# A change to a kernel

A Trainium2 kernel in raw Bass for eight cores. Each change is traced through the code before it is run; then its result is given, and at the end why.

## The kernel

This version passes the check below. Parts that the changes do not touch are left out, as marked.

~~~python
import numpy as np
import ml_dtypes
import concourse.bass as bass
import concourse.mybir as mybir
from concourse.bass_utils import run_bass_kernel_spmd
from contextlib import ExitStack
F32 = mybir.dt.float32
I32 = mybir.dt.int32
BF16 = mybir.dt.bfloat16
AF = mybir.ActivationFunctionType
ALU = mybir.AluOpType
AX = mybir.AxisListType
# ... lines 13 to 15 left out
NP = H // 2
# ... lines 17 to 88 left out
        a_l=rows(np.asarray(inp["L0_ffn_a"], f32)),
    )
SEMS = (
    "ld_small", "ld_buv", "ld_wdkv", "ld_wdq", "ld_wkr", "ld_wk", "ld_wuv", "ld_wq", "ld_tail",
    "ld_ht0", "ld_ht1", "ld_ht2", "ld_ht3", "ld_tabk0", "ld_tabk1", "ld_h0", "ld_tabq", "st_cq0", "st_cq1",
    "st_rk0", "st_rk1",
    "ld_krot0", "ld_krot1", "ld_cq", "st_rqa", "st_rqc",
    "ld_qr0", "ld_qr1", "ld_qr2", "ld_qr3", "ld_qr4", "ld_qr5", "ld_qr6", "ld_qr7",
    "st_sum0", "st_sum1", "ld_sum0", "ld_sum1", "st_rec", "ld_rec", "st_wo", "st_wf", "ld_wj0", "ld_wj1", "st_max", "ld_max",
    "ld_wo0", "ld_wo1", "ld_wo2", "ld_wo3", "ld_wf0", "ld_wf1", "ld_wf2", "ld_wf3", "ld_wfk",
    "ld_x0", "ld_x1", "st_x0", "st_x1", "st_out0", "st_out1",
    "ld_xe0", "ld_xe1", "ld_xe2", "ld_xe3", "st_end",
    "d_z", "d_me", "d_x", "d_u", "d_p",
    "init", "zb_zero", "zero_done", "a_pad", "x1b_done",
# ... lines 103 to 109 stand in the diff
    NQT = S // 512
    NKC = S // 128
    NSP = S // 512
    NPAIR = NQT * NP
    NPASS = 2 * NPAIR
    UPP = NKC // 2
    NU = NPASS * UPP
    AP = UPP - 1
    NACT = NPASS * AP
    NBURST = NU // 2
    TU = 2 * NP * UPP
    LAST = NQT - 1
    nc = bass.Bass("TRN2", target_bir_lowering=False, dynamic_dma_scratch_size=8192)
    dr = {}
# ... lines 124 to 167 left out
    bpad_sb = sbt("bpad_sb", [128, 1024], BF16)
# ... lines 169 to 179 left out
    rbc = sbt("rbc", [128, 512], F32)
# ... lines 181 to 183 left out
    de_sb = sbt("de_sb", [128, 512], F32)
# ... lines 185 to 201 left out
    PS = nc.alloc_psum_tensor("PS", [128, 4096], F32)
    PSb = PS.ap().bitcast(BF16)
    def bank(b):
        return PS[:, 512 * b:512 * (b + 1)]
# ... lines 206 to 212 left out
    def osb_tok(qt, sub, c):
        o = 4096 * (qt % 2) + 512 * c + 128 * sub
        return osb[:, o:o + 128]
    def osb_sub(qt, sub):
        o = 4096 * (qt % 2)
        return osb[:, o:o + 4096].rearrange("p (c t) -> p c t", t=512)[
            :, :, 128 * sub:128 * (sub + 1)]
# ... lines 220 to 223 left out
    ckv_sb = (Psb[:, 3072:3584], Psb[:, 3584:4096])
    cqst = (x1b[:, 0:512], x1b[:, 512:1024])
    rbcb = rbc.ap().bitcast(BF16)
    krs = rbcb[:, 512:1024]
    v_last = 1024 * (NKC - 4)
    kra = (Vsb[:, v_last:v_last + 512], rbcb[:, 0:512])
    krc = (Vsb[:, v_last + 512:v_last + 1024], pvc.ap().bitcast(BF16)[:, 0:512])
    rec = de_sb[:, 0:256]
    deb, dmb = de_sb.ap().bitcast(BF16), dm_sb.ap().bitcast(BF16)
    kcos = (deb[:, 0:512], deb[:, 512:1024])
    ksin = (dmb[:, 0:512], dmb[:, 512:1024])
    def ht_total(s):
        return 32 * (s // 4 + 1) - (16 if s % 4 == 0 else 0)
    def cq_stores(s):
# ... lines 238 to 243 stand in the diff
    zbe = [Vsb[:, 4096 + 128 * i:4096 + 128 * (i + 1)] for i in range(4)]
    wfk_at = LAST * TU + 2 * UPP * 8192 // S
    xe_at = LAST * TU + 2 * UPP * 16384 // S
    act_units = [g for g in range(NU) if g % UPP != DR]
    act_no = {g: a for a, g in enumerate(act_units)}
    pairs = []
    for P in range(NPASS):
        own = [g for g in act_units if g // UPP == P] + [P * UPP + DR]
        pairs += [(own[k], own[k + 1]) for k in range(0, UPP, 2)]
    burst_of = {g: b for b, pair in enumerate(pairs) for g in pair}
    q0_at = [(s, k) for s in range(2 if NSP > 4 else 1, NSP + 1)
             for k in ((0, 2) if NSP > 4 else (0, 2, 4))][:10]
    q0_steps = [("qr", 0, 0), ("qr", 0, 1)] + [("qp", 0, p) for p in range(NP)]
    events = []
    def at(tile, t, st):
        events.append((tile * TU + t * TU / 256, len(events), st))
    when_q7 = 4
    for T in range(NQT):
# ... lines 262 to 289 left out
        for lo, st in seq:
# ... lines 291 to 293 left out
            while u < lo * TU / 256 or credit < cost or ended:
                u += 2
                credit = min(credit, 1.0) + {3: 2.0, 5: 1.0, 7: 1.0}.get(u * TU // 256 % UPP, 1.75)
# ... lines 297 to 299 left out
            when[st] = u * 256 / TU
# ... lines 301 to 336 left out
    n_misc = 0
    for k in range(2):
        misc_no["qr", 0, k] = n_misc
        n_misc += 1
    for p in range(NP):
        misc_no["qp", 0, p] = n_misc
        n_misc += 1
    for tm, _, st in events:
        bg_at.setdefault(min(int(tm), NU - 1), []).append(st)
    for g in sorted(bg_at):
        for st in bg_at[g]:
            if st[0] in ("qr", "qp", "tr", "z") or (st[0], st[-1]) in (("o", 8), ("f", 8)):
                misc_no[st] = n_misc
                n_misc += 1
# ... lines 351 to 356 left out
    for P in range(NPASS):
        for k, off in enumerate((3, 4, 5)):
            ps_at.setdefault(min((P + 1) * UPP + off, NU), []).append((P, k))
    for P in range(NPAIR):
        for k, off in enumerate((10, 10, 11, 24)):
            pr_at.setdefault(min((P + 1) * 2 * UPP + off, NU), []).append((P, k))
    d_at = {}
    for P in range(NPASS):
        for off, k in ((1, "z"), (2, "m0"), (3, "e0"), (5, "u0"), (5, "x0"), (6, "p0"),
                       (7, "m1"), (8, "e1"), (9, "u1"), (9, "x1"), (10, "p1")):
            d_at.setdefault(P * UPP + DR + off, []).append((P, k))
    with ExitStack() as ctx:
        sem = {n: ctx.enter_context(nc.semaphore(n)) for n in SEMS}
# ... lines 370 to 386 left out
        def _(sp):
# ... lines 388 to 394 left out
            def q_step(st):
                qt, par = st[1], st[1] % 2
                tau = 512 * qt
                if st[0] == "ql":
                    if qt:
                        sp.wait_ge(st_cq[par], 16 * cq_stores(qt))
                        sp.wait_ge(sem["mm_misc"], misc_no["qp", qt - 1, 7] + 1)
                        sp.wait_ge(sem["rope_q"], 5 * qt)
# ... lines 403 to 408 left out
                if st[0] == "rs":
                    sp.wait_ge(sem["ev_misc"], misc_no["qr", qt, 1] + 1)
                    sp.dma_start(out=rotq_scr[128:256, 512 * par:512 * (par + 1)],
                                 in_=qrc[:, :]).then_inc(sem["st_rqc"], 16)
                    sp.wait_ge(sem["rope_q"], 5 * qt + 5)
                    sp.dma_start(out=rotq_scr[0:128, 512 * par:512 * (par + 1)],
                                 in_=qra[:, :]).then_inc(sem["st_rqa"], 16)
                if st[0] == "qs":
# ... lines 417 to 419 left out
                    sp.wait_ge(sem["ev_misc"], misc_no["qp", qt, p] + 1)
# ... lines 421 to 440 left out
            for s in range(NSP):
# ... lines 442 to 445 left out
                sp.wait_ge(sem["rope_k"], 5 * s + 5)
# ... lines 447 to 452 left out
                    sp.dma_start(out=cq_scr[:, tau:tau + 512], in_=cqst[s % 2]
                                 ).then_inc(st_cq[s % 2], 16)
                    rot_load(s - 1)
                if s == 0:
                    q_step(("ql", 0))
                if s == 3:
                    q_step(("rs", 0))
                if s >= 4:
                    for p in range(NP):
                        if q0_at[2 + p][0] == s - 1 or (s == 4 and q0_at[2 + p][0] < s - 1):
                            q_step(("qs", 0, p))
            rot_load(NSP - 1)
            for p in range(NP):
                if q0_at[2 + p][0] >= NSP - 1 or NSP == 4:
# ... lines 467 to 472 stand in the diff
                        sp.wait_ge(ld_sum[hq], 32 * (P // 2))
                    sp.dma_start(out=sum_scr[hq:hq + 1, :].rearrange("o (j q) -> (o j) q", q=256),
                                 in_=de_sb[0:128:32, 0:256]).then_inc(st_sum[hq], 16)
                if k == 2:
                    sp.wait_ge(st_sum[hq], 16 * (P // 2 + 1))
                    if P >= 2:
                        sp.wait_ge(sem["st_rec"], 16 * (P // 2))
                    src = sum_scr[hq:hq + 1, :].rearrange("o (k h c e) -> o k h c e", k=2, h=2, e=8)
                    for hh in range(2):
                        r0 = 64 * hh + 32 * hq
                        sp.dma_start(out=rg[r0:r0 + 32, :].rearrange("p (k e) -> p k e", e=8),
# ... lines 484 to 489 stand in the diff
                        sp.wait_ge(sem["ld_rec"], 32 * P)
                    sp.dma_start(out=rec_scr[0:1, :].rearrange("o (p e) -> (o p) e", e=8),
                                 in_=rg[:, 0:8]).then_inc(sem["st_rec"], 16)
                if k == 2:
                    sp.wait_ge(sem["st_rec"], 16 * (P + 1))
                    if P:
                        sp.wait_ge(sem["nrm_done"], P)
                    for hh in range(2):
                        sp.dma_start(out=rbc[64 * hh:64 * (hh + 1), :],
                                     in_=rec_scr[0:1, 512 * hh:512 * (hh + 1)].partition_broadcast(64)
                                     ).then_inc(sem["ld_rec"], 16)
            def tail_step(st):
                if st[0] == "xl":
                    qt, ph, sub = st[1:]
# ... lines 504 to 506 left out
                    elif (n - 2) % 8 < 4:
# ... lines 508 to 517 left out
                if st[0] == "ap":
                    qt, ph, sub = st[1:]
                    n = ln_no(qt, ph, sub)
                    sp.wait_ge(sem["ln_dve"], 4 * n + 4)
# ... lines 522 to 532 left out
                if st[0] == "wl":
# ... lines 534 to 536 left out
                    elif j >= 2:
# ... lines 538 to 554 left out
            for g in range(NU + 1):
# ... lines 556 to 564 left out
                if g == wfk_at:
                    sp.wait_ge(sem["s_done"], wfk_at)
                    for c in range(4):
                        sp.wait_ge(sem["st_wf"], 128)
                        sp.dma_start(out=wfk[:, 2048 * c:2048 * (c + 1)],
                                     in_=wf_p[:, 2048 * c:2048 * (c + 1)]
                                     ).then_inc(sem["ld_wfk"], 16)
                if g == xe_at:
                    sp.wait_ge(sem["s_done"], xe_at)
                    for i in range(4):
                        sp.dma_start(out=XE[i], in_=dr["h"][512 * LAST + 128 * i:
                                                            512 * LAST + 128 * (i + 1), :]
                                     ).then_inc(ld_xe[i], 16)
            for i in range(4):
                for hf in range(2):
                    sp.wait_ge(sem["fin_e"], 2 * i + hf + 1)
                    sp.dma_start(out=out_d[512 * LAST + 128 * i:512 * LAST + 128 * (i + 1),
                                           512 * hf:512 * (hf + 1)],
                                 in_=XE[i][:, 512 * hf:512 * (hf + 1)]).then_inc(sem["st_end"], 16)
            sp.wait_ge(st_out[0], 16 * 2 * LAST)
            sp.wait_ge(st_out[1], 16 * 2 * LAST)
            sp.wait_ge(sem["st_end"], 16 * 8)
        @block.gpsimd
        def _(gp):
# ... lines 589 to 612 left out
            gp.memset(mone_sb[:, :], -1.0).then_inc(sem["mone_set"], 1)
# ... lines 614 to 627 left out
            gp.dma_start(out=bpad_sb[:, :], in_=dr["bpad"]).then_inc(sem["ld_tail"], 16)
            def tail_step(st):
                if st[0] == "la":
# ... lines 631 to 633 left out
                    gp.wait_ge(sem["ln_dve"], 4 * n + 3)
# ... lines 635 to 639 left out
                if st[0] == "ap" and st[2] == 1:
                    qt, ph, sub = st[1:]
                    n = ln_no(qt, ph, sub)
                    gp.wait_ge(sem["ln_dve"], 4 * n + 4)
                    if n == 0:
                        gp.wait_ge(sem["st_wf"], 128)
                    elif sub:
# ... lines 647 to 653 left out
                        gp.wait_ge(sem["mm_cq"], NSP)
                        gp.dma_start(
                            out=wbuf[:, 2048 * c:2048 * (c + 1)].rearrange("p (j k) -> p j k", k=1024),
                            in_=dr["W_o"][256 * c:256 * (c + 1), :].rearrange("(j p) k -> p j k", p=128)
                        ).then_inc(ld_wo[c], 16)
                    else:
                        gp.wait_ge(sem["mm_misc"], misc_no["f", qt, 3, 1, 8] + 1)
                        gp.dma_start(out=wbuf[:, 2048 * c:2048 * (c + 1)],
                                     in_=wo_p[:, 2048 * c:2048 * (c + 1)]).then_inc(ld_wo[c], 16)
                if st[0] == "wf":
                    qt, c = st[1:]
                    gp.wait_ge(sem["st_wf"], 128)
                    gp.wait_ge(sem["st_wo"], 64)
                    gp.wait_ge(sem["mm_misc"], misc_no["o", qt, 3, 1, 8] + 1)
# ... lines 668 to 674 stand in the diff
                        gp.wait_ge(sem["st_rec"], 16 * P)
                    else:
                        gp.wait_ge(sem["mone_set"], 1)
                    gp.tensor_tensor(rg[:, 0:8], rg[:, 0:8], rg[:, 8:16], op=ALU.add
                                     ).then_inc(sem["sum_add"], 1)
                    gp.wait_ge(sem["sum_add"], P + 1)
                    gp.tensor_tensor(rg[:, 0:8], rg[:, 0:8], mone_sb[:, :], op=ALU.pow
                                     ).then_inc(sem["rec_done"], 1)
            for g in range(NU + 1):
                for P, k in pr_at.get(g, ()):
# ... lines 685 to 690 stand in the diff
            gp.memset(Vsb[32:33, 4096:4608], 1.0).then_inc(sem["init"], 1)
        @block.tensor
        def _(pe):
            def cols_mm(out, w, x, start, stop):
                for j in range(4):
                    m = pe.matmul(out[32 * j:32 * (j + 1), :], w[:, 32 * j:32 * (j + 1)], x,
                                  start=start, stop=stop)
                return m
            def q_mm(qt, out, w):
                if qt:
                    return cols_mm(out, w, cq_sb[:, :], True, True)
                return pe.matmul(out, w, cq_sb[:, :])
            def q_step(st):
                qt = st[1]
                n = misc_no[st]
                out = bank(7) if qt else bank(1)
                if st[0] == "qr":
# ... lines 708 to 713 left out
                    if n:
                        pe.wait_ge(sem["ev_misc"], n)
                    q_mm(qt, out, wqr_sb[:, 128 * blk:128 * (blk + 1)]
                         ).then_inc(sem["mm_misc"], 1)
                if st[0] == "qp":
                    p = st[2]
                    pe.wait_ge(sem["ev_misc"], n)
                    q_mm(qt, out, wq_sb[:, 128 * p:128 * (p + 1)]
                         ).then_inc(sem["mm_misc"], 1)
            def ckv_mm(s):
# ... lines 724 to 730 left out
                for c in range(8):
                    if s == 0 and c == 4:
                        pe.wait_ge(ld_ht[0], ht_total(0))
                    m = pe.matmul(bank(0), wdkv_sb[:, 128 * c:128 * (c + 1)],
                                  hT[:, 512 * c:512 * (c + 1)], start=(c == 0), stop=(c == 7))
                m.then_inc(sem["mm_ckv"], 1)
            def kr_cq_mm(s, n):
                hT, c = hTb[s % 4], n % 8
                if n < 16:
# ... lines 740 to 744 left out
                    m = pe.matmul(bank(2 + blk),
# ... lines 746 to 749 left out
                else:
                    if n == 16 and s == 0:
                        pe.wait_ge(sem["ld_wdq"], 16)
                    if n == 16 and s:
                        pe.wait_ge(sem["ev_cq"], s)
                        done = sum(1 for a, _ in q0_at if a <= s)
                        pe.wait_ge(sem["ev_misc"], done)
                    m = pe.matmul(bank(1), wdq_sb[:, 128 * c:128 * (c + 1)],
# ... lines 758 to 760 left out
            def kv_mm(s, k):
# ... lines 762 to 769 left out
                pe.matmul(bank(4 + k % 2), wk_sb[:, 128 * k:128 * (k + 1)], ckv
                          ).then_inc(sem["mm_kn"], 1)
                i, half = k // 2, k % 2
                if 8 * s + k >= 2:
                    pe.wait_ge(sem["ev_v"], 8 * s + k - 1)
                pe.matmul(bank(6 + half), ckv[:, 128 * i:128 * (i + 1)],
# ... lines 776 to 788 left out
            def tail_step(st):
                qt = st[1]
                if st[0] == "o":
                    sub, half, c = st[2:]
                    if c == 0:
                        pe.wait_ge(sem["ev_misc"], misc_of(st))
                    if sub == 0 and half == 0 and c < 8:
                        pe.wait_ge(sem["nrm_done"], NP * qt + c + 1)
                        if c % 2 == 0:
                            pe.wait_ge(ld_wo[c // 2], 16 * (qt + 1))
                    if c < 8:
                        cols_mm(bank(7), osb_tok(qt, sub, c),
                                wbuf[:, 1024 * c + 512 * half:1024 * c + 512 * (half + 1)],
                                c == 0, False)
                    else:
                        if qt == 0 and sub == 0 and half == 0:
                            pe.wait_ge(sem["ld_tail"], 32)
                        cols_mm(bank(7), sel_sb[:, :], bpad_sb[:, 512 * half:512 * (half + 1)],
                                False, True).then_inc(sem["mm_misc"], 1)
                if st[0] == "tr":
                    sub = st[2]
                    pe.wait_ge(sem["ev_misc"], misc_no[st])
                    pe.wait_ge(sem["x1b_done"], 4 * qt + sub + 1)
                    for c in range(8):
                        for j in range(4):
                            t = pe.transpose(
                                PSb[32 * j:32 * (j + 1), 7168 + 128 * c:7168 + 128 * (c + 1)],
                                x1b[:, 128 * c + 32 * j:128 * c + 32 * (j + 1)], ident_sb[:, :])
                    t.then_inc(sem["mm_misc"], 1)
                if st[0] == "z":
                    sub = st[2]
                    pe.wait_ge(sem["ev_misc"], misc_no[st])
# ... lines 821 to 823 left out
                    for c in range(8):
                        m = pe.matmul(PS[0:32, 3584:3712], a_sb[:, 16 * c:16 * c + 32],
                                      osb_tok(qt, sub, c), start=(c == 0), stop=(c == 7))
                    m.then_inc(sem["mm_misc"], 1)
                if st[0] == "f":
                    sub, half, c = st[2:]
                    if c == 0:
                        pe.wait_ge(sem["ev_misc"], misc_of(st))
                    if sub == 0 and half == 0 and c % 2 == 0 and c < 8:
                        pe.wait_ge(ld_wf[c // 2], 16 * (qt + 1))
                    if c < 8:
                        cols_mm(bank(7), osb_tok(qt, sub, c),
                                wbuf[:, 1024 * c + 512 * half:1024 * c + 512 * (half + 1)],
                                c == 0, False)
                    else:
                        cols_mm(bank(7), zb_sb[:, :], bpad_sb[:, 512 * half:512 * (half + 1)],
                                False, True).then_inc(sem["mm_misc"], 1)
            def scores(g):
                P, r = g // UPP, g % UPP
                qt, p, hq = P // (2 * NP), P // 2 % NP, P % 2
                b0 = 1024 * (g % 3)
                if g == 0:
# ... lines 846 to 848 left out
                    pe.wait_ge(sem["ev_misc"], 10)
# ... lines 850 to 855 left out
                if g >= 3:
                    if (g - 3) % UPP != DR:
                        pe.wait_ge(sem["exp_done"], act_no[g - 3] + 1)
                    else:
                        pe.wait_ge(sem["d_z"], (g - 3) // UPP + 1)
                if r == 0 and hq == 0:
                    pe.wait_ge(ld_qr[p], 32 * (qt + 1))
                q0 = 512 * p + 256 * hq
                for kk in range(2):
                    k0 = S * p + 128 * (2 * r + kk)
                    for hh in range(2):
                        rows = slice(64 * hh, 64 * (hh + 1))
                        o0 = b0 + 512 * hh + 256 * kk
                        m = pe.matmul(PS[:, o0:o0 + 256], Ksb[rows, k0:k0 + 128],
                                      Qsb[rows, q0:q0 + 256], tile_position=(64 * hh, 0))
                m.then_inc(sem["s_done"], 1)
            def burst(c):
                x, y = pairs[c - 2]
                P = x // UPP
                p = P // 2 % NP
                first, last = (c - 2) % (UPP // 2) == 0, (c - 1) % (UPP // 2) == 0
                if c == 2:
                    pe.wait_ge(sem["zero_done"], 1)
                    pe.wait_ge(sem["ev_kn"], 8 * NSP)
                    pe.wait_ge(sem["ev_v"], 8 * NSP)
                    pe.wait_ge(sem["init"], 4)
                if first and P:
                    pe.wait_ge(sem["den_done"], P)
                    pe.wait_ge(sem["pvc_done"], P)
                pe.wait_ge(sem["exp_done"], act_no[x] + 1)
                work = [(x % UPP, Psb, 1024 * (act_no[x] % 5))]
# ... lines 887 to 889 left out
                else:
                    pe.wait_ge(sem["exp_done"], act_no[y] + 1)
                    work.append((y % UPP, Psb, 1024 * (act_no[y] % 5)))
                if first:
                    for j in range(4):
                        pe.matmul(PS[32 * j:32 * (j + 1), 3072:3584], zero_sb[:, :],
                                  ones_sb[:, 0:1].broadcast_to([128, 512]), start=True, stop=False)
                for n, (r, src, p0) in enumerate(work):
                    for kk in range(2):
                        for j in range(4):
                            v0 = 1024 * (2 * r + kk) + 128 * p + 32 * j
                            m0 = p0 + 512 * (j // 2) + 256 * kk
                            pe.matmul(PS[32 * j:32 * (j + 1), 3072:3328], Vsb[:, v0:v0 + 32],
                                      src[:, m0:m0 + 256], start=False, stop=False)
                for n, (r, src, p0) in enumerate(work):
                    for j in range(4):
                        m0 = p0 + 512 * (j % 2) + 256 * (j // 2)
# ... lines 907 to 912 stand in the diff
                    scores(2 * c + 1)
                if c >= 2:
                    burst(c)
                for st in bg_at.get(2 * c, []) + bg_at.get(2 * c + 1, []):
                    if st[0] in ("qr", "qp"):
# ... lines 918 to 923 stand in the diff
                                 start=False, stop=(c == 7))
            def out_bias(i, half):
                pe.matmul(bank(2 * i + half), sel_sb[:, :], bpad_sb[:, 512 * half:512 * (half + 1)],
                          start=True, stop=False)
# ... lines 928 to 934 stand in the diff
            for i, half in early:
# ... lines 936 to 941 stand in the diff
                    if (i, half) not in early:
                        out_bias(i, half)
                    for c in range(7 if (i, half) in early else 0, 8):
                        m = out_mm(i, half, c)
                    m.then_inc(sem["mm_oe"], 1)
            def turn(i):
                pe.wait_ge(sem["x1b_e"], i + 1)
                pe.wait_ge(sem["add_e"], 2 * i + 2)
                for c in range(8):
                    t = pe.transpose(PSb[:, 2048 * i + 128 * c:2048 * i + 128 * (c + 1)],
                                     x1be[i][:, 128 * c:128 * (c + 1)], ident_sb[:, :])
                t.then_inc(sem["tr_e"], 1)
            def lora(i):
                b0 = 1024 * i + 512
                pe.wait_ge(sem["x1t_e"], i + 1)
                for c in range(8):
# ... lines 958 to 983 stand in the diff
                if s >= 2:
                    act.wait_ge(st_rk[s % 2], 32 * (s // 2))
                act.wait_ge(sem["mm_kr"], 2 * s + blk + 1)
                act.activation((krc if blk else kra)[s % 2], bank(2 + blk), AF.Identity,
                               bias=bkr_sb[:, blk:blk + 1]).then_inc(sem["ev_kr"], 1)
            for s in range(NSP + 1):
                if s == 0:
                    act.wait_ge(sem["ld_small"], 32)
                if s < NSP:
                    act.wait_ge(sem["mm_ckv"], s + 1)
                    if s >= 2:
                        act.wait_ge(sem["mm_v"], 8 * (s - 1))
                    act.activation(ckv_sb[s % 2], bank(0), AF.Identity, bias=bdkv_sb[:, 0:1]
                                   ).then_inc(sem["ev_ckv"], 1)
                for k in range(8):
                    if s:
                        t0 = S * k + 512 * (s - 1)
                        act.wait_ge(sem["mm_kn"], 8 * (s - 1) + k + 1)
                        act.activation(Ksb[:, t0:t0 + 512], bank(4 + k % 2), AF.Identity,
                                       bias=bkc_sb[:, k:k + 1]).then_inc(sem["ev_kn"], 1)
# ... lines 1004 to 1007 left out
                if s < NSP:
# ... lines 1009 to 1011 left out
                    act.activation(cqst[s % 2] if s else cq_sb[:, :], bank(1), AF.Identity,
                                   bias=bdq_sb[:, 0:1]).then_inc(sem["ev_cq"], 1)
            for a, g in enumerate(act_units):
                act.wait_ge(sem["s_done"], g + 1)
                if a >= 5:
                    act.wait_ge(sem["pv_done"], burst_of[act_units[a - 5]] + 1)
                if a == 2:
                    act.wait_ge(sem["ev_v"], 8 * NSP)
                act.activation(Psb[:, 1024 * (a % 5):1024 * (a % 5 + 1)],
                               PS[:, 1024 * (g % 3):1024 * (g % 3 + 1)],
                               AF.Exp, scale=ESCALE).then_inc(sem["exp_done"], 1)
            cell = [wjs[:, 32 * i:32 * (i + 1)] for i in range(4)]
            def inv_std(i, ph):
                c0 = 16 * ph
                n = 4 * ph + i
                act.wait_ge(sem["mv_e"], n + 1)
                act.activation(cell[i][:, c0 + 14:c0 + 15], cell[i][:, c0 + 13:c0 + 14], AF.Ln,
                               bias=eps_sb[:, 0:1]).then_inc(sem["lnr_e"], 1)
# ... lines 1030 to 1047 stand in the diff
                for hf in range(2):
                    act.activation(XE[i][:, 512 * hf:512 * (hf + 1)],
                                   XE[i][:, 512 * hf:512 * (hf + 1)], AF.Identity,
                                   bias=cell[i][:, 30:31], scale=cell[i][:, 31:32]
                                   ).then_inc(sem["fin_e"], 1)
        @block.vector
        def _(dve):
            def rot_swap(a, sw, name):
                dve.tensor_copy(sw[0:64, :], a[64:128, :]).then_inc(sem[name], 1)
                dve.tensor_copy(sw[64:128, :], a[0:64, :]).then_inc(sem[name], 1)
            def rot_mult(a, sw, cos, sin, name, n0):
                dve.wait_ge(sem[name], n0 + 2)
                dve.tensor_tensor(a, a, cos, op=ALU.mult).then_inc(sem[name], 1)
                dve.tensor_tensor(sw, sw, sin, op=ALU.mult).then_inc(sem[name], 1)
            def rot_add(a, sw, name, n0):
                dve.wait_ge(sem[name], n0 + 4)
                dve.tensor_tensor(a, a, sw, op=ALU.add).then_inc(sem[name], 1)
            def q_step(st):
                qt = st[1]
                if st[0] == "qr":
# ... lines 1068 to 1073 left out
                    dve.tensor_scalar((qrc if blk else qra)[:, :], bank(7 if qt else 1), bqr_sb[:, blk:blk + 1],
                                      QSCALE, op0=ALU.add, op1=ALU.mult).then_inc(sem["ev_misc"], 1)
                if st[0] == "rope":
                    k = st[2]
                    if k == 0:
                        dve.wait_ge(sem["ld_tabq"], 32 * (qt + 1))
                        dve.wait_ge(sem["ev_misc"], misc_no["qr", qt, 0] + 1)
                        if qt:
                            dve.wait_ge(sem["rope_q"], 5 * qt)
                        dve.tensor_copy(qrs[0:64, :], qra[64:128, :]).then_inc(sem["rope_q"], 1)
                    if k == 1:
                        dve.tensor_copy(qrs[64:128, :], qra[0:64, :]).then_inc(sem["rope_q"], 1)
                    if k == 2:
                        dve.wait_ge(sem["rope_q"], 5 * qt + 2)
                        dve.tensor_tensor(qra[:, :], qra[:, :], cos_sb[:, :], op=ALU.mult
                                          ).then_inc(sem["rope_q"], 1)
                    if k == 3:
                        dve.tensor_tensor(qrs[:, :], qrs[:, :], sin_sb[:, :], op=ALU.mult
                                          ).then_inc(sem["rope_q"], 1)
                    if k == 4:
                        rot_add(qra[:, :], qrs[:, :], "rope_q", 5 * qt)
                if st[0] == "qp":
                    p = st[2]
                    dve.wait_ge(sem["mm_misc"], misc_no[st] + 1)
                    if qt:
                        dve.wait_ge(sem["s_done"], ((qt - 1) * NP + p + 1) * 2 * UPP)
                    dve.tensor_scalar(Qsb[:, 512 * p:512 * (p + 1)], bank(7 if qt else 1), bqc_sb[:, p:p + 1],
                                      QSCALE, op0=ALU.add, op1=ALU.mult).then_inc(sem["ev_misc"], 1)
            def v_evac(s, k):
# ... lines 1103 to 1109 left out
                dve.tensor_tensor(Vsb[:, v0:v0 + 512], bank(6 + half),
                                  buv_sb[:, 512 * half:512 * (half + 1)], op=ALU.add
                                  ).then_inc(sem["ev_v"], 1)
            for s in range(NSP + 1):
                a, n0 = kra[s % 2], 5 * s
                for k in range(8):
# ... lines 1116 to 1119 left out
                    if s < NSP and k == 3:
                        dve.wait_ge(sem["ev_kr"], 2 * s + 1)
                        if s:
                            dve.wait_ge(sem["rope_k"], n0)
                        rot_swap(a, krs, "rope_k")
                    if s < NSP and k == 4:
                        dve.wait_ge(ld_tabk[s % 2], 32 * (s // 2 + 1))
                        rot_mult(a, krs, kcos[s % 2], ksin[s % 2], "rope_k", n0)
                    if s < NSP and k == 5:
                        rot_add(a, krs, "rope_k", n0)
                    if s == q0_at[1][0] and k == 7:
                        for i in range(5):
                            q_step(("rope", 0, i))
            def pass_step(P, k):
# ... lines 1134 to 1150 stand in the diff
                    for hq in range(2):
                        c0, n = (0, 2) if P % 3 == 0 else (256, 2) if P % 3 == 2 else (512 * (1 - hq), 1)
                        if n == 1 or hq == 0:
                            m = dve.tensor_tensor(osb_pair(qt, p)[:, 256 * hq:256 * (hq + n)], pvc[:, c0:c0 + 256 * n],
                                                  rbc[:, 256 * hq:256 * (hq + n)], op=ALU.mult)
                    m.then_inc(sem["nrm_done"], 1)
            def d_step(P, k):
                if k == "z":
                    g = P * UPP + DR
                    dve.wait_ge(sem["s_done"], g + 1)
                    if P:
                        dve.wait_ge(sem["d_p"], 2 * P)
                    dve.tensor_scalar(dz_i[:, :], PS[:, 1024 * (g % 3):1024 * (g % 3 + 1)], EBIAS, 0.0,
                                      op0=ALU.add, op1=ALU.max).then_inc(sem["d_z"], 1)
                    return
                half = int(k[1])
                n = 2 * P + half
                dz_h, dzi_h = dz_sb[:, 512 * half:512 * (half + 1)], dz_i[:, 512 * half:512 * (half + 1)]
                if k[0] == "m":
                    dve.wait_ge(sem["d_z"], P + 1)
                    if n:
                        dve.wait_ge(sem["d_p"], n)
# ... lines 1173 to 1179 stand in the diff
                if k[0] == "u":
                    dve.wait_ge(sem["d_me"], 2 * n + 1)
                    dve.scalar_tensor_tensor(dm_sb[:, :], dm_sb[:, :], P2_BETA, dm_sb[:, :],
                                             op0=ALU.add, op1=ALU.mult).then_inc(sem["d_u"], 1)
                if k[0] == "x":
                    dve.wait_ge(sem["d_me"], 2 * n + 2)
                    dve.scalar_tensor_tensor(dz_h, de_sb[:, :], P2_ROOT, dz_h, op0=ALU.mult,
                                             op1=ALU.add).then_inc(sem["d_x"], 1)
                if k[0] == "p":
                    dve.wait_ge(sem["d_u"], n + 1)
                    dve.wait_ge(sem["d_x"], n + 1)
                    if P:
                        dve.wait_ge(sem["pv_done"], NBURST // NPASS * P)
                    dve.scalar_tensor_tensor(dP_sb[:, 512 * half:512 * (half + 1)], dm_sb[:, :], P2_GAMMA,
                                             dz_h, op0=ALU.add, op1=ALU.mult
                                             ).then_inc(sem["d_p"], 1)
            def stats(n, half):
                dve.wait_ge(sem["ln_dve"], 4 * n + half)
                dve.bn_stats(bns[:, 6 * half:6 * (half + 1)], Xh(n, half)).then_inc(sem["ln_dve"], 1)
                if half:
                    dve.wait_ge(sem["ln_dve"], 4 * n + 2)
                    dve.bn_aggr(mv[:, :], bns[:, :]).then_inc(sem["ln_dve"], 1)
            def tail_step(st):
                if (st[0], st[-1]) in (("o", 8), ("f", 8)):
# ... lines 1204 to 1208 left out
                    dve.tensor_tensor(Xh(n, half), bank(7), Xh(n, half), op=ALU.add
                                      ).then_inc(sem["ev_misc"], 1)
                if st[0] == "st":
                    qt, ph, sub, half = st[1:]
                    dve.wait_ge(sem["ev_misc"], misc_of(("of"[ph - 1], qt, sub, half)) + 1)
                    stats(ln_no(qt, ph, sub), half)
                if st[0] == "ap":
                    n = ln_no(*st[1:])
                    dve.wait_ge(sem["ln_rstd"], 2 * n + 2)
                    dve.tensor_scalar(Xt(n), Xt(n), mv[:, 0:1], rstd[:, 0:1], op0=ALU.subtract,
                                      op1=ALU.mult).then_inc(sem["ln_dve"], 1)
                if st[0] == "tr":
                    qt, sub = st[1:]
                    dve.wait_ge(sem["mm_misc"], misc_no[st] + 1)
                    dve.tensor_copy(osb_sub(qt, sub),
                                    PSb[:, 7168:8192].rearrange("p (c t) -> p c t", t=128)
                                    ).then_inc(sem["ev_misc"], 1)
                if st[0] == "z":
# ... lines 1227 to 1230 left out
                    dve.tensor_copy(zb_sb[0:16, :], PS[0:16, 3584:3712]).then_inc(sem["ev_misc"], 1)
# ... lines 1232 to 1246 left out
                        if j == 8:
                            dve.wait_ge(st_cq[0], 16 * cq_stores(NSP - 2))
                            dve.wait_ge(st_cq[1], 16 * cq_stores(NSP - 1))
                        else:
                            dve.wait_ge(sem["st_wf"], 16 * (j - 8))
                        dve.tensor_scalar(x1b[:, :], Xt(j), MAGIC, scl[:, 1:2], op0=ALU.subtract,
                                          op1=ALU.mult).then_inc(sem["wqz"], 1)
                if st[0] == "ws":
                    dve.wait_ge(sem["ld_max"], 16)
                    dve.tensor_reduce(scl[:, 0:1], wjs[:, :], axis=AX.X, op=ALU.max
                                      ).then_inc(sem["wscl"], 1)
                    dve.wait_ge(sem["wscl"], 2)
                    dve.tensor_scalar(scl[:, 1:2], scl[:, 0:1], float(np.float32(1.0 / 7.0)), None,
                                      op0=ALU.mult).then_inc(sem["wscl"], 1)
                    dve.wait_ge(sem["wscl"], 3)
                    dve.reciprocal(scl[:, 2:3], scl[:, 1:2]).then_inc(sem["wscl"], 1)
            for g in range(NU + 1):
                for P, k in d_at.get(g, ()):
                    d_step(P, k)
                for P, k in ps_at.get(g, ()):
                    pass_step(P, k)
                for P, k in pr_at.get(g, ()):
                    pair_step(P, k)
                for st in bg_at.get(g, ()):
                    if st[0] in ("qr", "qp", "rope"):
                        q_step(st)
                    else:
                        tail_step(st)
            cell = [wjs[:, 32 * i:32 * (i + 1)] for i in range(4)]
            def add_stats(i, ph):
                c0 = 16 * ph
                for half in range(2):
                    n = 8 * ph + 2 * i + half
                    hs = slice(512 * half, 512 * (half + 1))
                    dve.wait_ge(sem["mm_fe" if ph else "mm_oe"], 2 * i + half + 1)
# ... lines 1282 to 1285 left out
                    dve.tensor_tensor(XE[i][:, hs], bank(2 * i + half), XE[i][:, hs], op=ALU.add
                                      ).then_inc(sem["add_e"], 1)
                    dve.wait_ge(sem["add_e"], add_no[ph, i, half] + 1)
                    dve.bn_stats(cell[i][:, c0 + 6 * half:c0 + 6 * (half + 1)], XE[i][:, hs]
                                 ).then_inc(sem["bn_e"], 1)
                dve.wait_ge(sem["bn_e"], 2 * (4 * ph + i) + 2)
                dve.bn_aggr(cell[i][:, c0 + 12:c0 + 14], cell[i][:, c0:c0 + 12]
                            ).then_inc(sem["mv_e"], 1)
            add_no = {}
            def neg_mean(i, ph):
                c0 = 16 * ph
                n = 4 * ph + i
                dve.wait_ge(sem["lnr_e"], 2 * n + 2)
                dve.wait_ge(sem["mv_e"], n + 1)
                dve.tensor_scalar(cell[i][:, c0 + 14:c0 + 15], cell[i][:, c0 + 12:c0 + 13],
                                  cell[i][:, c0 + 15:c0 + 16], -1.0, op0=ALU.mult, op1=ALU.mult
                                  ).then_inc(sem["nb_e"], 1)
            def norm1(i):
                dve.wait_ge(sem["x1b_e"], i + 1)
                dve.tensor_scalar(XE[i], XE[i], cell[i][:, 12:13], cell[i][:, 15:16],
                                  op0=ALU.subtract, op1=ALU.mult).then_inc(sem["x1_e"], 1)
            def z_copy(i):
                dve.wait_ge(sem["mm_ze"], i + 1)
                if i == 0:
                    dve.wait_ge(sem["init"], 5)
# ... lines 1311 to 1319 stand in the diff
                    for half in range(2):
                        add_no[st[2], st[1], half] = n_add
                        n_add += 1
            for st in order:
                if st[0] == "a":
                    add_stats(st[1], st[2])
                if st[0] == "b":
                    neg_mean(st[1], st[2])
                if st[0] == "n":
                    norm1(st[1])
                if st[0] == "z":
                    z_copy(st[1])
    return nc
def kernel(**inputs):
    h_all = np.asarray(inputs["L0_attn_h"], np.float32)
    B, S, _ = h_all.shape
# ... lines 1336 to 1348 left out
~~~

## The check

Each version is built for the chip and then run in the instruction-level simulator with its race detector on. The run must end, and the outputs must be finite and agree with the reference within bounds. A version can fail by a data race, a semaphore race, a deadlock, NaN or inf, wrong values, a read of memory that it has not written, or a refusal by the build. The simulator fills memory that was never written with NaN and refuses most reads of bytes that still belong to an earlier tile.

## Change 1, to the kernel above

~~~diff
--- before.py
+++ after.py
@@ -103,7 +103,7 @@
     "mm_ckv", "mm_cq", "mm_kr", "mm_kn", "mm_v", "s_done", "pv_done", "mm_misc",
     "mm_oe", "tr_e", "mm_ze", "mm_fe",
     "ev_ckv", "ev_cq", "ev_kr", "ev_kn", "exp_done", "ln_rstd", "x1b_e", "x1t_e", "fin_e", "lnr_e",
-    "rope_k", "ev_v", "rope_q", "ev_misc", "den_done", "pvc_done", "sum_add", "mone_set", "rec_done", "nrm_done", "ln_dve",
+    "rope_k", "ev_v", "rope_q", "ev_misc", "den_done", "pvc_done", "sum_add", "mone_set", "sel_s", "mm_se", "rec_e", "rec_done", "nrm_done", "ln_dve",
     "wj_free", "wq1", "wqz", "wscl", "add_e", "bn_e", "mv_e", "x1_e", "z_e", "nb_e",
 )
 def build_program(S):
@@ -238,6 +238,8 @@
         return s // 2 if s % 2 == 0 else s // 2 + 1
     dz_i, dm_i, de_i = (t.ap().bitcast(I32) for t in (dz_sb, dm_sb, de_sb))
     KsbF = Ksb.ap().bitcast(F32)
+    selS = KsbF[:, 8192:8320]
+    sel_at = LAST * TU + 2 * UPP * 5
     wfk = Ksb[:, 0:8192]
     XE = [KsbF[:, 4096 + 1024 * i:4096 + 1024 * (i + 1)] for i in range(4)]
     x1be = [Vsb[:, 1024 * i:1024 * (i + 1)] for i in range(4)]
@@ -467,6 +469,8 @@
                     q_step(("qs", 0, p))
             def pass_step(P, k):
                 hq = P % 2
+                if P >= NPASS - 2:
+                    return
                 if k == 1:
                     sp.wait_ge(sem["den_done"], P + 1)
                     if P >= 2:
@@ -484,6 +488,8 @@
                                      in_=src[:, :, hh].rearrange("o k c e -> (o c) k e")
                                      ).then_inc(ld_sum[hq], 16)
             def pair_step(P, k):
+                if P == NPAIR - 1:
+                    return
                 if k == 1:
                     sp.wait_ge(sem["rec_done"], P + 1)
                     if P:
@@ -668,7 +674,7 @@
                     gp.dma_start(out=wbuf[:, 2048 * c:2048 * (c + 1)],
                                  in_=wf_p[:, 2048 * c:2048 * (c + 1)]).then_inc(ld_wf[c], 16)
             def pair_step(P, k):
-                if k == 0:
+                if k == 0 and P < NPAIR - 1:
                     for hq in range(2):
                         gp.wait_ge(ld_sum[hq], 32 * (P + 1))
                     if P:
@@ -685,6 +691,13 @@
                     pair_step(P, k)
                 for st in bg_at.get(g, ()):
                     tail_step(st)
+            gp.wait_ge(sem["s_done"], sel_at)
+            gp.memset(selS, 0.0).then_inc(sem["sel_s"], 1)
+            gp.wait_ge(sem["sel_s"], 1)
+            for k in range(4):
+                gp.memset(KsbF[32 * k:32 * k + 1, 8192 + 64 * (k % 2):8256 + 64 * (k % 2)], 1.0
+                          ).then_inc(sem["sel_s"], 1)
+                gp.wait_ge(sem["sel_s"], k + 2)
             gp.wait_ge(sem["pv_done"], NBURST)
             gp.memset(Vsb[:, 4096:4608], 0.0).then_inc(sem["zb_zero"], 1)
             gp.wait_ge(sem["zb_zero"], 5)
@@ -907,6 +920,13 @@
                         m = pe.matmul(PS[32 * j:32 * (j + 1), 3328:3584], ones_sb[:, :],
                                       src[:, m0:m0 + 256], start=False, stop=last and n == 1)
                 m.then_inc(sem["pv_done"], 1)
+            def spread(hq):
+                pe.wait_ge(sem["den_done"], NPASS - 1 + hq)
+                if hq == 0:
+                    pe.wait_ge(sem["ev_misc"], n_misc)
+                    pe.wait_ge(sem["sel_s"], 5)
+                pe.matmul(PS[:, 3584 + 256 * hq:3840 + 256 * hq], selS, de_sb[:, 0:256],
+                          start=True, stop=True).then_inc(sem["mm_se"], 1)
             for c in range(NU // 2 + 2):
                 if 2 * c < NU:
                     scores(2 * c)
@@ -918,6 +938,8 @@
                         q_step(st)
                     else:
                         tail_step(st)
+                if c == (NPASS - 1) * UPP // 2 + 2:
+                    spread(0)
             def out_mm(i, half, c):
                 return pe.matmul(bank(2 * i + half), osb_tok(LAST, i, c),
                                  wbuf[:, 1024 * c + 512 * half:1024 * c + 512 * (half + 1)],
@@ -928,7 +950,7 @@
             pe.wait_ge(sem["exp_done"], NACT)
             pe.wait_ge(sem["d_z"], NPASS)
             pe.wait_ge(sem["ev_misc"], n_misc)
-            early = [(0, 0), (0, 1), (1, 0), (1, 1), (2, 0), (2, 1), (3, 1)]
+            early = [(0, 0), (0, 1)]
             pe.wait_ge(sem["nrm_done"], NPAIR - 1)
             for c in range(4):
                 pe.wait_ge(ld_wo[c], 16 * (LAST + 1))
@@ -936,6 +958,8 @@
                 out_bias(i, half)
                 for c in range(7):
                     out_mm(i, half, c)
+                if (i, half) == (0, 0):
+                    spread(1)
             pe.wait_ge(sem["nrm_done"], NPAIR)
             for i in range(4):
                 for half in range(2):
@@ -958,26 +982,28 @@
                     m = pe.matmul(PS[0:16, b0:b0 + 128], a_sb[:, 16 * c:16 * (c + 1)],
                                   osb_tok(LAST, i, c), start=(c == 0), stop=(c == 7))
                 m.then_inc(sem["mm_ze"], 1)
-            def ffn(i):
-                if i == 0:
+            def ffn(i, half):
+                if i == 0 and half == 0:
                     pe.wait_ge(sem["ld_wfk"], 64)
-                for half in range(2):
-                    if half:
-                        pe.wait_ge(sem["z_e"], i + 1)
-                    for c in range(8):
-                        pe.matmul(bank(2 * i + half), osb_tok(LAST, i, c),
-                                  wfk[:, 1024 * c + 512 * half:1024 * c + 512 * (half + 1)],
-                                  start=(c == 0), stop=False)
-                    if half == 0:
-                        pe.wait_ge(sem["z_e"], i + 1)
-                    pe.matmul(bank(2 * i + half), zbe[i], bpad_sb[:, 512 * half:512 * (half + 1)],
-                              start=False, stop=True).then_inc(sem["mm_fe"], 1)
-            for i in range(5):
-                if i < 4:
-                    turn(i)
-                    lora(i)
-                if i >= 1:
-                    ffn(i - 1)
+                if half:
+                    pe.wait_ge(sem["z_e"], i + 1)
+                for c in range(8):
+                    pe.matmul(bank(2 * i + half), osb_tok(LAST, i, c),
+                              wfk[:, 1024 * c + 512 * half:1024 * c + 512 * (half + 1)],
+                              start=(c == 0), stop=False)
+                if half == 0:
+                    pe.wait_ge(sem["z_e"], i + 1)
+                pe.matmul(bank(2 * i + half), zbe[i], bpad_sb[:, 512 * half:512 * (half + 1)],
+                          start=False, stop=True).then_inc(sem["mm_fe"], 1)
+            turn(0)
+            lora(0)
+            for i in range(4):
+                ffn(i, 0)
+                if i < 3:
+                    turn(i + 1)
+                ffn(i, 1)
+                if i < 3:
+                    lora(i + 1)
         @block.scalar
         def _(act):
             def kr_evac(s, blk):
@@ -1030,18 +1056,16 @@
                 act.wait_ge(sem["lnr_e"], 2 * n + 1)
                 act.activation(cell[i][:, c0 + 15:c0 + 16], cell[i][:, c0 + 14:c0 + 15], AF.Exp,
                                scale=-0.5).then_inc(sem["lnr_e"], 1)
-            for i in range(5):
-                if i < 4:
-                    inv_std(i, 0)
-                    act.wait_ge(sem["nb_e"], i + 1)
-                    act.activation(x1be[i], XE[i], AF.Identity, bias=cell[i][:, 14:15],
-                                   scale=cell[i][:, 15:16]).then_inc(sem["x1b_e"], 1)
-                if i >= 1:
-                    act.wait_ge(sem["tr_e"], i)
-                    act.activation(osb_sub(LAST, i - 1),
-                                   PSb[:, 2048 * (i - 1):2048 * (i - 1) + 1024].rearrange(
-                                       "p (c t) -> p c t", t=128), AF.Copy
-                                   ).then_inc(sem["x1t_e"], 1)
+            for i in range(4):
+                inv_std(i, 0)
+                act.wait_ge(sem["nb_e"], i + 1)
+                act.activation(x1be[i], XE[i], AF.Identity, bias=cell[i][:, 14:15],
+                               scale=cell[i][:, 15:16]).then_inc(sem["x1b_e"], 1)
+                act.wait_ge(sem["tr_e"], i + 1)
+                act.activation(osb_sub(LAST, i),
+                               PSb[:, 2048 * i:2048 * i + 1024].rearrange(
+                                   "p (c t) -> p c t", t=128), AF.Copy
+                               ).then_inc(sem["x1t_e"], 1)
             for i in range(4):
                 inv_std(i, 1)
                 act.wait_ge(sem["nb_e"], 4 + i + 1)
@@ -1134,17 +1158,27 @@
                 hq = P % 2
                 if k == 0:
                     dve.wait_ge(sem["pv_done"], NBURST // NPASS * (P + 1))
-                    if P:
+                    if P and P < NPASS - 1:
                         dve.wait_ge(st_sum[1 - hq], 16 * ((P + 1) // 2))
                     dve.tensor_copy(rec, PS[:, 3328:3584]).then_inc(sem["den_done"], 1)
                     if P >= 3:
                         dve.wait_ge(sem["nrm_done"], (P - 3) // 2 + 1)
                     dve.tensor_copy(pvc[:, 256 * (P % 3):256 * (P % 3 + 1)], PS[:, 3072:3328]
                                     ).then_inc(sem["pvc_done"], 1)
+            def spread_rec(hq):
+                dve.wait_ge(sem["mm_se"], hq + 1)
+                dve.wait_ge(sem["nrm_done"], NPAIR - 1)
+                dve.reciprocal(rbc[:, 256 * hq:256 * (hq + 1)], PS[:, 3584 + 256 * hq:3840 + 256 * hq]
+                               ).then_inc(sem["rec_e"], 1)
             def pair_step(P, k):
                 qt, p = P // NP, P % NP
+                if k == 3 and P == NPAIR - 1:
+                    for hq in range(2):
+                        spread_rec(hq)
+                    dve.wait_ge(sem["rec_e"], 2)
+                elif k == 3:
+                    dve.wait_ge(sem["ld_rec"], 32 * (P + 1))
                 if k == 3:
-                    dve.wait_ge(sem["ld_rec"], 32 * (P + 1))
                     dve.wait_ge(sem["pvc_done"], 2 * (P + 1))
                     if qt >= 2 and p == 0:
                         dve.wait_ge(sem["mm_misc"], misc_no["f", qt - 2, 3, 1, 8] + 1)
@@ -1173,7 +1207,9 @@
                     dve.tensor_scalar(dm_i[:, :], dzi_h, 0x007FFFFF, 0x3F800000,
                                       op0=ALU.bitwise_and, op1=ALU.bitwise_or).then_inc(sem["d_me"], 1)
                 if k[0] == "e":
-                    if P and half == 0:
+                    if P == NPASS - 1 and half == 0:
+                        dve.wait_ge(sem["mm_se"], 1)
+                    elif P and half == 0:
                         dve.wait_ge(st_sum[(P - 1) % 2], 16 * ((P + 1) // 2))
                     dve.tensor_scalar(de_i[:, :], dzi_h, 0x7F800000, None, op0=ALU.bitwise_and
                                       ).then_inc(sem["d_me"], 1)
@@ -1311,9 +1347,9 @@
                 dve.tensor_copy(zbe[i][0:16, :], PS[0:16, 1024 * i + 512:1024 * i + 640]
                                 ).then_inc(sem["z_e"], 1)
             order = [("a", 0, 0), ("b", 0, 0), ("a", 1, 0), ("n", 0), ("b", 1, 0), ("z", 0),
-                     ("a", 2, 0), ("n", 1), ("b", 2, 0), ("a", 3, 0), ("n", 2), ("b", 3, 0),
-                     ("z", 1), ("a", 0, 1), ("n", 3), ("b", 0, 1), ("z", 2), ("a", 1, 1), ("b", 1, 1),
-                     ("z", 3), ("a", 2, 1), ("b", 2, 1), ("a", 3, 1), ("b", 3, 1)]
+                     ("a", 2, 0), ("n", 1), ("b", 2, 0), ("z", 1), ("a", 3, 0), ("n", 2), ("b", 3, 0),
+                     ("z", 2), ("a", 0, 1), ("n", 3), ("b", 0, 1), ("a", 1, 1), ("z", 3), ("b", 1, 1),
+                     ("a", 2, 1), ("b", 2, 1), ("a", 3, 1), ("b", 3, 1)]
             n_add = 0
             for st in order:
                 if st[0] == "a":
~~~

### Trace

1. Hunks in order.
 - `SEMS` gains `sel_s`, `mm_se`, `rec_e`.
 - `selS` is a view of `KsbF` columns 8192:8320; `sel_at` is a unit count.
 - SP `pass_step` returns for the last two passes, and SP `pair_step` for the last pair.
 - Pool skips the last pair's sum and builds `selS`.
 - PE gains `spread`, writing bank 7, called at `c == (NPASS - 1) * UPP // 2 + 2` and after early (0,0).
 - `early` shrinks to banks 0 and 1.
 - `ffn` is split by half and interleaved with `turn` and `lora`.
 - ACT's loop now evacuates tile i in the same iteration that normalises it.
 - DVE `pass_step`, `spread_rec`, `pair_step` and the `e` step change waits.
 - DVE `order` is permuted.

2. `selS` placement. Pair p reads `Ksb` from `S * p`. The slot count `5` in `sel_at`, beside `2 * UPP * 16384 // S`, fits S = 4096: bf16 columns 16384:16640 belong to pair 4, read for the last time by the last tile's units below `LAST * TU + 2 * UPP * 5`. `gp.wait_ge(sem["s_done"], sel_at)` covers exactly those. `XE` ends at fp32 column 8192, so they only touch. `sel_s` goes 1, 2, 3, 4, 5 with a wait after each write; the one-partition memsets start at 0, 32, 64, 96.

3. Is the selector right? The ones matmuls use `512 * (j % 2) + 256 * (j // 2)`, so row 0 and row 64 hold the two key halves of head 0, rows 32 and 96 those of head 1. `selS` puts 1.0 at rows 0 and 64 in columns 0:64, and at rows 32 and 96 in columns 64:128. The product therefore spreads the head sums over partitions 0:64 and 64:128, as the `rbc` load did. Operands are fp32 in SBUF, output is fp32 in one bank: legal. The reciprocal has one PSUM input and an SBUF output: legal.

4. Is `de_sb` stable for `spread(0)`? Pass NPASS-2's copy increments `den_done` to NPASS-1, which `spread(0)` awaits. The next writer of `de_sb` is e0 of pass NPASS-1, now behind `mm_se >= 1`. The last denominator copy follows e0 on DVE and also waits for all bursts. Pass NPASS-2 itself still waits `st_sum[1]` for 16 * (NPASS/2 - 1), which the remaining odd passes supply. Closed.

5. Removed stores: with the last pair skipped on SP and Pool, does any wait still count it? DVE's `ld_rec` wait is in the `elif`, `st_rec` and `sum_add` stop at NPAIR-1, and `nrm_done` still reaches NPAIR through DVE. Nothing left short.

6. Can `spread(0)` hang? It needs `ev_misc` at `n_misc` and `sel_s` at 5. The latter is issued after Pool's whole loop. Any background step counted in `n_misc` and later than unit (NPASS-1) * UPP + 5, or a Pool wait on a late DVE step behind e0, would close a cycle. The schedule is in left-out lines 262 to 336, so this stays undecided. At that c, the pass NPASS-2 bursts are already issued (its last is at c one lower), so `den_done` itself is reachable.

7. The tail order. DVE: a0, b0, a1, n0, b1, z0.
 - b1 needs `inv_std(1, 0)`, which ACT reaches after `tr_e` 1; PE issues `turn(0)` before anything needing z0.
 - `ffn(0, 0)` needs `z_e` 1, and z0 waits for `lora(0)` and for `init` 5.
 - Middle: b2 needs ACT past `tr_e` 2; `turn(2 - 1)` follows `ffn(0, 0)`, already free. z1 then follows `lora(1)`.
 - Last: b(0,1) needs `tr_e` 4, from `turn(3)` after `ffn(2, 0)`, which needs `z_e` 3, and z2 precedes it. z3 needs `lora(3)` after `ffn(2, 1)`.
 - All four first-phase adds still precede (a,0,1), so `add_e >= 2 * i + 2` keeps its meaning. No cycle.

8. Output banks. Banks 2 to 7 are now begun after `nrm_done` NPAIR, which follows the last `pvc` copy and both reciprocals. Each early group has `range(7, 8)` left, each other one gets its bias and all eight. Closed.

9. Bank 7 between `spread(1)` and `spread_rec(0)`. DVE at g = NU does the denominator copy (`den_done` = NPASS), then the `pvc` copy, then `dve.wait_ge(sem["mm_se"], 1)`, satisfied since the earlier spread, and reads `PS[:, 3584:3840]`. PE's `spread(1)` waits only `den_done` NPASS and writes `PS[:, 3840:4096]`. Columns 3584 to 4096 are one 2 KiB bank on the same partitions. What orders the read against that write?

10. The candidates: `mm_se` of 2 is awaited before the second reciprocal, not the first. `rec_e` is waited on by DVE only. `nrm_done` NPAIR-1 was met before both. `den_done` is raised before the first reciprocal, so it cannot place PE after it. The intervening bias and seven `out_mm` delay PE by about 8 x 215 ns, against two DVE copies and a reciprocal; that is time, not an order. The Trainium skill's PSUM page states that a TensorE write and a VectorE read in one bank and quadrant collide at disjoint columns too, so disjoint halves do not close it. Data bits are unaffected: `start=True` in the second spread clears flags, not the first half's values.

11. Weighing. Arithmetic, buffer reuse and the permuted tail hold. The hang in step 6 depends on unseen lines. The open finding is the unordered pair on bank 7, certain as a missing order, though actual overlap depends on timing and the columns differ. The forecast is a bank conflict reported as a data race, with a pass remaining plausible if the two accesses stay apart in time.

Verdict before the run: it fails with a data race (chance of passing: 45 in 100).

### Result

The version failed with a data race.

~~~text
PsumBankConflict: PSUM bank conflict (core 0): PE WRITE(PS) and the earlier DVE READ(PS) both use PSUM bank 7, partitions 0-31, and nothing orders them: the earlier instruction is DVE instruction #2393 and engine PE is only synchronized with DVE instructions through #2391.
Prior Instruction I-59612 : DVE Reciprocal out=[dt.float32@rbc_set:[[512, 128], [1, 256]]] in=[dt.float32@PS_set+3584:[[4096, 128], [1, 256]]]  update:S[rec_e]++1
Current Instruction I-47320 :  PE Matmult out=[dt.float32@PS_set+3840:[[4096, 128], [1, 256]]] in=[dt.float32@de_sb_set:[[512, 128], [1, 256]], dt.float32@Ksb_set+8192:[[16384, 128], [1, 128]]] start_tensor_calc=True stop_tensor_calc=True tile_size=(128, 128) tile_position=(0, 0)  update:S[mm_se]++1
~~~

## Trying a fix

Steps 9 and 10 found this: DVE #2393 is `spread_rec(0)` reading columns 3584:3840, while `spread(1)` writes 3840:4096 of bank 7, with PE synchronized only through #2391, the `den_done` copy. `spread(1)` must also wait for `rec_e` 1.

~~~diff
--- before.py
+++ after.py
@@ -926,4 +926,6 @@
                     pe.wait_ge(sem["ev_misc"], n_misc)
                     pe.wait_ge(sem["sel_s"], 5)
+                else:
+                    pe.wait_ge(sem["rec_e"], 1)
                 pe.matmul(PS[:, 3584 + 256 * hq:3840 + 256 * hq], selS, de_sb[:, 0:256],
                           start=True, stop=True).then_inc(sem["mm_se"], 1)
~~~

The first reciprocal raises `rec_e` to 1 and needs only `mm_se` 1 and `nrm_done` NPAIR-1, so no cycle forms; the second follows `mm_se` 2. Later bank 7 writes wait `nrm_done` NPAIR. The message shows that PE got past `spread(0)`, so step 6's hang did not occur. The permuted tail and the values have not yet run and rest partly on left-out lines; that is the main remaining risk. Chance of passing: 88 in 100.

The patched version passed the check.

The pass confirms that PE's wait for `rec_e` 1 closes the pair and no hang follows; no chip run was made. The patch cures the fault and gives up the overlap of the second spread, and the early work behind it, with the first reciprocal. The forecast's "needs only `mm_se` 1 and `nrm_done` NPAIR-1" omits DVE's program order: the copies stand first, behind `pv_done`. All bursts precede `spread(1)`, so no cycle forms.

## Why change 1 failed

A bank is guarded by bank and partitions, not by columns. The Trainium skill's PSUM page gives this rule: a TensorE write against a VectorE read in one bank and quadrant raises `PSUM_COLLISION`, mostly with wrong data for the reader, so a chip run would be at risk whenever the two overlap in time. Before the change the last pair's sums went through DMA, and PE's bias into bank 7 came behind `ev_misc` at `n_misc`, with no DVE read of that bank left open.

The trace in hindsight. The forecast was right, by the right cause. Steps 9 and 10 decided it, and both hold: none of `mm_se`, `rec_e` or `nrm_done` placed PE's second spread after DVE's first reciprocal. Step 11 was wrong to let a pass depend on the two accesses staying apart in time: the message calls the read the earlier instruction and reports that nothing orders the two.

Step 2 took S = 4096 from the slot count, a guess, since S is not printed in the kernel. The message bears it out: a `Ksb` row of 16384 fp32 elements is 32768 bf16 columns, or 8 * 4096.

Step 6 rested on left-out schedule lines. The patched version keeps the place and waits of `spread(0)` and ends, so that hang is settled for the simulator. The pass likewise settles there the selector and tail order of steps 3 and 7.

To carry over. When two matmuls write separate column ranges of one PSUM bank in the same 32-partition quadrant, check that the second write is ordered against the other engine's read of the first, before it or after it; disjoint columns do not separate them.
